# Gated selective-scan block with a top-3 mixture-of-experts feed-forward

A Trainium2 kernel in raw Bass, and a series of changes to it. Each change is traced through the code, then its result is given.

For each batch the kernel projects a context, runs a short causal convolution, a selective scan over `DS` states and a gated residual, and then a feed-forward of one shared and seven routed experts. The first batch's front runs alone; afterwards the front of batch `m` is interleaved with the expert steps of batch `b` through the `between` and `after` callbacks. PE does projections, transposes and expert matmuls into PSUM, ACT the table functions and PSUM copies, and DVE the convolution taps, products and scans, while SP issues most of the DMAs. Buffers such as `u`, `dA`, `st` and the `ps_mid` banks are reused throughout. Counting semaphores such as `mid_done`, `mid_read`, `conv_done`, `ut_done` and `in_staged` order such reuses by exact counts.

## The inputs

The reference program's inputs, by name, type and shape:

~~~text
x: float32 [4, 512, 512]
ctx_1024: float32 [4, 512, 256]
g_xattn: float32 [1]
g_ffn: float32 [1]
L0_xattn_in_proj_w: float32 [512, 256]
L0_xattn_conv_w: float32 [512, 4]
L0_xattn_conv_b: float32 [512]
L0_xattn_x_proj_w: float32 [48, 512]
L0_xattn_dt_proj_w: float32 [512, 16]
L0_xattn_dt_proj_b: float32 [512]
L0_xattn_A_log: float32 [512, 16]
L0_xattn_D: float32 [512]
L0_ffn_W1: float32 [7, 512, 512]
L0_ffn_Wg: float32 [7, 512, 512]
L0_ffn_W2: float32 [7, 512, 512]
L0_ffn_Ws1: float32 [512, 512]
L0_ffn_Wsg: float32 [512, 512]
L0_ffn_Ws2: float32 [512, 512]
L0_ffn_gate_w: float32 [512, 7]
L0_ffn_gate_b: float32 [7]
L0_ffn_biases: float32 [7]
~~~

## The kernel

This version passes the check below. Parts that the changes do not touch are left out, as marked.

~~~python
from contextlib import ExitStack
import concourse.bass as bass
from concourse import mybir
F32 = mybir.dt.float32
F32R = mybir.dt.float32r
ALU = mybir.AluOpType
ACT = mybir.ActivationFunctionType
AX_X = mybir.AxisListType.X
P = 128
NAMES = ["x", "ctxT", "g_xattn", "g_ffn", "in_wT", "conv_w", "conv_b", "xproj_wT", "dt_wT", "dt_b", "A_log", "D",
         "W1", "Wg", "W2", "Ws1", "Wsg", "Ws2", "gate_w", "gate_b", "biases", "ident", "earlier"]
def gated_block(nc, t, out):
    NB, L, DI = t["x"].shape
    DM = t["ctxT"].shape[1]
    NE = t["W1"].shape[0]
    DS = t["A_log"].shape[1]
    DC = t["conv_w"].shape[1]
    DR = t["dt_wT"].shape[0]
    XP = DR + 2 * DS
    TOP_K = 3
    EPS = 1e-5
    T = DI // P
    KM = DM // P
    STEPS = NE + 1
    assert L == DI and t["W1"].shape[1:] == (DI, DI)
    assert DS == 16 and NE == 7 and NB >= 3
    xd_dram = nc.dram_tensor("xd_scratch", (NB, 2 * DS, L), F32, kind="Internal").ap()
    xin_dram = nc.dram_tensor("xin_scratch", (NB, P, T, L), F32, kind="Internal").ap()
    split_dram = nc.dram_tensor("split_scratch", (STEPS, 3, P, T, 2 * DI), F32, kind="Internal").ap()
    with ExitStack() as ctx:
        def sb(name, shape, dt=F32):
            return ctx.enter_context(nc.sbuf_tensor(name, shape, dt))
        def sem(name):
            return ctx.enter_context(nc.semaphore(name))
# ... lines 35 to 59 left out
        y_rows = sb("y_rows", [P, T, DI])
        z2 = sb("z2", [P, T, L])
        x1 = z2
        x_rows = delta
        xdbl = sb("xdbl", [XP, L])
# ... lines 65 to 73 left out
        rstd = sb("rstd", [P, T])
        acc = sb("acc", [P, T, DI])
        x_hi = sb("x_hi", [P, T, L], F32R)
        x_lo = sb("x_lo", [P, T, L], F32R)
        h_tmp = [sb(f"h_tmp{i}", [P, L]) for i in range(2)]
        h_hi = sb("h_hi", [P, T, L], F32R)
        h_lo = sb("h_lo", [P, T, L], F32R)
        w_raw = [sb(f"w{n}_raw", [P, T, DI]) for n in "1g2"]
        w_split = [sb(f"w{n}_split", [P, T, 2 * DI], F32R) for n in "1g2"]
        logits = sb("logits", [P, T, NE])
        lmax = sb("lmax", [P, T])
        probs = sb("probs", [P, T, NE])
        psum_ = sb("psum_", [P, T])
        biased = sb("biased", [P, T, NE])
        pause = sb("pause", [P, 1])
        rank = sb("rank", [P, T, NE])
        coef = sb("coef", [P, T, NE])
        next_ctxT = acc[:, 0:KM]
        ps_h1 = [ctx.enter_context(nc.psum_tensor(f"ps_h1{i}", [P, L], F32)) for i in range(2)]
        ps_hg = ctx.enter_context(nc.psum_tensor("ps_hg", [P, L], F32))
        ps_y = [ctx.enter_context(nc.psum_tensor(f"ps_y{i}", [P, L], F32)) for i in range(3)]
        ps_mid = [ctx.enter_context(nc.psum_tensor(f"ps_mid{i}", [P, L], F32)) for i in range(2)]
        conv_ps = [ps_h1[0], ps_h1[1], ps_hg, ps_y[0]]
        first_y = conv_ps
        staged = [acc[:, KM + i, :] for i in range(2)]
        conv_ld = sem("conv_ld")
        const_ld = sem("const_ld")
        setup_v = sem("setup_v")
        setup_a = sem("setup_a")
        ctx_ld = sem("ctx_ld")
        next_ctx_ld = sem("next_ctx_ld")
        xz_ld = sem("xz_ld")
        xres_ld = sem("xres_ld")
        bc_ld0 = sem("bc_ld0")
        bc_ld1 = sem("bc_ld1")
        in_w_ld = sem("in_w_ld")
        warm = sem("warm")
        in_staged = sem("in_staged")
        xin_st = [sem(f"xin_st{i}") for i in range(2)]
        xin_ld = sem("xin_ld")
# ... lines 114 to 169 left out
        RING = len(bc_ld)
# ... lines 171 to 176 left out
        WARM_START, WARM_CONV, WARM_NORM = 9, 5, 20
        NCONV = 2
        NCONST = 12
        AHEAD = 2
        def some(count):
            return not (isinstance(count, int) and count <= 0)
        def half(w, j, low):
# ... lines 184 to 190 left out
        FRONT = ["xproj", "init0", "dt0", "init1", "dt1", "ccols", "dt2", "init2", "dt3", "init3", "z0", "z1", "z2", "z3"]
        FIRST_FRONT = ["xproj", "dt0", "dt1", "dt2", "dt3", "ccols", "z0", "z1", "z2", "z3"]
        MID_FIRST = len(FIRST_FRONT) + T * DS + T
        MID_TURN = len(FRONT) + T * DS + T + 2
# ... lines 195 to 213 left out
        def _(sp):
# ... lines 215 to 228 left out
            def load_xin(m):
                sp.wait_ge(scan_done, 2 * (DS * m - 1))
                sp.dma_start(dA[0][:], xin_dram[bass.ds(m, 1)].rearrange("a p t l -> p (a t) l")).then_inc(xin_ld, 16)
            def load_x(m):
                if some(m):
                    sp.wait_ge(scan_done, 2 * DS * m)
                sp.dma_start(dA[1][:], t["x"][bass.ds(m, 1)].rearrange("a (i p) d -> p (a i) d", p=P)).then_inc(xz_ld, 16)
            def load_x_rows(m):
                sp.wait_ge(da_ready, T * DS * (m + 1))
                sp.dma_start(x_rows[:], t["x"][bass.ds(m, 1)].rearrange("a (i p) d -> p (a i) d", p=P)).then_inc(xres_ld, 16)
            def store_xd(m):
                sp.wait_ge(*taken(m, front_place(m, "xproj")))
                sp.dma_start(xd_dram[bass.ds(m, 1)].rearrange("a r l -> (a r) l"), xdbl[DR:XP, :]).then_inc(xd_st, 16)
            def load_b(m, n):
# ... lines 243 to 248 left out
            def load_matrix(w, name, hi, lo, step, e):
                if some(step):
                    sp.wait_ge(hi, T * step)
                    sp.wait_ge(lo, T * step)
                src = t[name] if e is None else t[name][bass.ds(e, 1)].rearrange("a d h -> (a d) h")
                sp.dma_start(w_raw[w][:], src.rearrange("(k p) h -> p k h", p=P)).then_inc(raw_ld[w], 16)
# ... lines 255 to 259 left out
            def store_part(w, step, j):
                hi, lo = ((w1h, w1l), (wgh, wgl), (w2h, w2l))[w]
                sp.wait_ge(hi, T * step + j + 1)
                sp.wait_ge(lo, T * step + j + 1)
                dst = split_dram[bass.ds(step, 1)][:, w, :, j, :].rearrange("a p c -> (a p) c")
                sp.dma_start(dst, w_split[w][:, j, :].bitcast(F32)).then_inc(split_st[w][j], 16)
            def store_up(step, tiles=range(T)):
                for j in tiles:
                    store_part(0, step, j)
                    store_part(1, step, j)
# ... lines 270 to 294 left out
            load_x(0)
            load_up(0, None)
            load_down(0, None)
            load_ctx(2)
            store_xd(0)
            load_b(0, 0)
            load_b(0, 1)
            load_ctx(3)
            for n in range(RING, DS):
                load_b(0, n)
                q = n - 4
                if 0 <= q < 3 * T:
                    store_part(q // T, 0, q % T)
                    if q % T == T - 1:
                        load_matrix(q // T, ("W1", "Wg", "W2")[q // T], *((w1h, w1l), (wgh, wgl), (w2h, w2l))[q // T], 1, 0)
            load_x_rows(0)
            for i in range(2):
                sp.wait_ge(xin_st[i], 16 * (NB - 1) * T // 2)
            load_xin(1)
            load_x(1)
            store_up(1, (0, 1, 2))
            store_xd(1)
            load_b(1, 0)
            load_b(1, 1)
            store_up(1, (3,))
            load_up(2, 1)
            store_down(1)
            load_down(2, 1)
            store_up(2)
            load_up(3, 2)
            load_b(1, 2)
            for e in range(2, NE):
                n = 3 * (e - 2) + RING + 1
                store_down(e)
                load_down(e + 1, e)
# ... lines 330 to 338 left out
            load_xin(2)
            load_x_rows(1)
            load_x(2)
            store_down(NE)
# ... lines 343 to 380 left out
        def _(pe):
# ... lines 382 to 385 left out
            def keep_warm(count, bank):
                for _ in range(count):
                    pe.matmul(bank[:], gw_hi[:, 0, :], gw_hi[:].rearrange("p k e -> p (k e)"),
                              start=True, stop=True).then_inc(warm, 1)
            def in_proj(m, et, part=range(KM)):
                context = next_ctxT if m % 2 else ctxT
                if m == 0:
                    bank = conv_ps[et]
                else:
                    bank = ps_y[1 + et % 2]
                    if T * (m - 1) + et >= 2 and 0 in part:
                        pe.wait_ge(in_staged, T * (m - 1) + et - 1)
                    if et == 0 and 0 in part:
                        if m % 2:
                            pe.wait_ge(next_ctx_ld, 16 * ((m + 1) // 2))
                        else:
                            pe.wait_ge(ctx_ld, 16 * (m // 2 + 1))
                for k in part:
                    mm = pe.matmul(bank[:], in_w[:, k, et * P:(et + 1) * P], context[:, k, :],
                                   start=k == 0, stop=k == KM - 1)
                if KM - 1 in part:
                    mm.then_inc(inproj_done, 1)
            def mid_free(bank, before):
                if some(before):
                    pe.wait_ge(mid_read[bank], before)
            def front(m, *names):
                for name in names:
                    bank, before = mid(m, front_place(m, name))
                    ps, kind, i = ps_mid[bank], name.rstrip("0123"), int(name[-1]) if name[-1] in "0123" else 0
                    mid_free(bank, before)
                    if kind == "xproj":
                        for et in range(T):
                            pe.wait_ge(u_ready, T * m + et + 1)
                            mm = pe.matmul(ps[0:XP, :], xproj_w[:, et, :], u[:, et, :], start=et == 0, stop=et == T - 1)
                    elif kind == "init":
                        for et in range(T):
                            mm = pe.matmul(ps[:, et * P:(et + 1) * P], u[:, et, i * P:(i + 1) * P], diag_D[:, et, :],
                                           start=True, stop=True)
                    elif kind == "dt":
                        pe.wait_ge(*taken(m, front_place(m, "xproj")))
                        mm = pe.matmul(ps[:], dt_w[:, i * P:(i + 1) * P], xdbl[0:DR, :], start=True, stop=True)
                    elif kind == "ccols":
                        pe.wait_ge(*taken(m, front_place(m, "xproj")))
                        for i in range(T):
                            mm = pe.matmul(ps[:, i * DS:(i + 1) * DS], xdbl[0:XP, i * P:(i + 1) * P],
                                           ident[0:XP, XP - DS:XP], start=True, stop=True)
                    else:
                        pe.wait_ge(zn_ready, T * (m + 1))
                        for et in range(T):
                            mm = pe.transpose(ps[:, et * P:(et + 1) * P], dA[1][:, et, i * P:(i + 1) * P], ident[:])
                    mm.then_inc(mid_done[bank], 1)
            def first_init(i):
# ... lines 438 to 440 left out
                mm.then_inc(init_done, 1)
            def first_add(n, i):
                pe.wait_ge(*taken(0, sum_place(0, n, i)))
                pe.matmul(first_y[i][:], ident[:], y_rows[:, i, :], start=False, stop=n == DS - 1).then_inc(first_sum, 1)
            def state_to_rows(m, n, i):
                bank, before = mid(m, sum_place(m, n, i))
                pe.wait_ge(scan_done, 2 * (DS * m + n + 1))
                mid_free(bank, before)
                for et in range(T):
                    mm = pe.transpose(ps_mid[bank][:, et * P:(et + 1) * P], st[n % 2][:, et, i * P:(i + 1) * P], ident[:])
                mm.then_inc(mid_done[bank], 1)
# ... lines 452 to 459 left out
            def router_columns(b):
                bank, before = mid_router(b, 0)
                mid_free(bank, before)
                for k in range(T):
                    mm = three_passes(ps_mid[bank][:], [gw_hi[:, k, :], gw_lo[:, k, :]], [x_hi[:, k, :], x_lo[:, k, :]],
                                      ((0, 0), (0, 1), (1, 0)), k == 0, k == T - 1)
                mm.then_inc(mid_done[bank], 1)
            def router_rows(b):
                bank, before = mid_router(b, 1)
                pe.wait_ge(mid_read[0], mid_router(b, 0)[1] + 1)
                mid_free(bank, before)
                for i in range(T):
                    mm = pe.matmul(ps_mid[bank][:, i * 8:i * 8 + NE], logits_T[:, i * P:(i + 1) * P], ident[0:NE, 0:NE],
                                   start=True, stop=True)
                mm.then_inc(mid_done[bank], 1)
# ... lines 475 to 510 left out
            def step_(step, between=lambda g: None, before_down=None):
                for j in range(T):
# ... lines 513 to 515 left out
                    between(2 * j + 1)
                if some(step):
                    pe.wait_ge(acc_done, T * step)
                down_high(step, (0, 1))
# ... lines 520 to 529 left out
            def shared_step(b, m=None):
                def between(g):
                    if g == 1:
                        router_columns(b)
                    if g == 3:
                        router_rows(b)
                    if m is not None:
                        front(m, *{5: ("xproj", "init0"), 6: ("dt0", "init1"), 7: ("dt1", "ccols"), 8: ("dt2", "init2"),
                                   9: ("dt3", "init3"), 10: ("z0", "z1")}.get(g, ()))
                pe.wait_ge(*taken(b, column_place(b, T - 1)))
                step_(STEPS * b, between)
            def state_sums(m, first):
                def between(g):
                    n = first + g // T
                    if 0 <= n < DS:
                        state_to_rows(m, n, g % T)
                return between
            def batch(b, m):
                shared_step(b, m)
                step_(STEPS * b + 1, lambda g: front(m, *{4: ("z2",), 5: ("z3",)}.get(g, ())))
                for e in range(2, NE):
                    step_(STEPS * b + e, state_sums(m, 3 * (e - 2)))
                step_(STEPS * b + NE, state_sums(m, DS - 1))
                x2_to_columns(m)
            pe.wait_ge(setup_v, 1)
            keep_warm(WARM_START, ps_h1[0])
            pe.wait_ge(in_w_ld, 16)
            pe.wait_ge(ctx_ld, 16)
            for et in range(T):
                in_proj(0, et)
            for et in range(2):
                in_proj(1, et)
            pe.wait_ge(const_ld, 16 * NCONST)
            pe.wait_ge(setup_v, 2)
            keep_warm(WARM_CONV, ps_mid[0])
            front(0, "xproj", "dt0", "dt1", "dt2", "dt3")
            pe.wait_ge(setup_a, 2 + T)
            for i in range(T):
                first_init(i)
            front(0, "ccols", "z0")
            in_proj(1, 2)
            in_proj(1, 3)
            front(0, "z1", "z2", "z3")
            for et in range(AHEAD):
                in_proj(2, et)
            for n in range(DS):
                state_to_rows(0, n, 0)
                for i in range(1, T):
                    state_to_rows(0, n, i)
                    first_add(n, i - 1)
                first_add(n, T - 1)
                q = AHEAD + n // 2
                if q < 2 * T:
                    in_proj(2 + q // T, q % T, (n % 2,))
            pe.wait_ge(in_staged, T * (NB - 1))
            pe.wait_ge(setup_v, 8)
            keep_warm(WARM_NORM, ps_y[1])
            x2_to_columns(0)
            batch(0, 1)
            with pe.Fori(1, NB - 1) as b:
                batch(b, b + 1)
            shared_step(NB - 1)
            with pe.Fori(1, STEPS) as e:
                step_(STEPS * (NB - 1) + e)
        @block.scalar
        def _(act):
            first = [
                (conv_w[:], t["conv_w"].rearrange("(t p) c -> p t c", p=P)),
                (conv_b[:], t["conv_b"]),
            ]
# ... lines 600 to 605 left out
            ]
            def front_conv(m, tiles=range(T)):
                if some(m):
                    act.wait_ge(bmul_done, 2 * DS * m)
                if some(m):
                    act.wait_ge(xin_ld, 16 * m)
                for et in tiles:
                    if not some(m):
                        act.wait_ge(inproj_done, et + 1)
                    act.activation(u[:, et, :], conv_in(m, et), ACT.Identity, bias=conv_b[:, et:et + 1],
                                   scale=conv_w[:, et, DC - 1:DC]).then_inc(tap0_done, 1)
            def front_tanh(m, tiles=range(T)):
                if some(m):
                    act.wait_ge(scan_done, 2 * DS * m)
                for et in tiles:
                    if some(m):
                        act.wait_ge(conv_done, T * (DC - 1) * m + T * (DC - 2) + et + 1)
                    else:
                        act.wait_ge(conv_done, (DC - 1) * (et + 1))
                    act.activation(dA[0][:, et, :], u[:, et, :], ACT.Tanh, scale=0.5).then_inc(ut_done, 1)
            def front_z(m, tiles):
                if some(m):
                    act.wait_ge(acc_done, T * (STEPS * (m - 1) + 1))
                for i in tiles:
                    bank, before = mid(m, front_place(m, f"z{i}"))
                    act.wait_ge(mid_done[bank], before + 1)
                    act.activation(z2[:, i, :], ps_mid[bank][:], ACT.Tanh, scale=0.5).then_inc(zt_ready, 1)
            def front_init(m, i):
                if i == 0 and some(m):
                    act.wait_ge(x1_ready, T * m)
                bank, before = mid(m, front_place(m, f"init{i}"))
                act.wait_ge(mid_done[bank], before + 1)
                act.activation(y_rows[:, i, :], ps_mid[bank][:], ACT.Copy).then_inc(mid_read[bank], 1)
            def front_xd(m):
                bank, before = mid(m, front_place(m, "xproj"))
                act.wait_ge(mid_done[bank], before + 1)
                if some(m):
                    act.wait_ge(xd_st, 16 * m)
                act.activation(xdbl[:], ps_mid[bank][0:XP, :], ACT.Copy).then_inc(mid_read[bank], 1)
            def front_ccols(m):
                bank, before = mid(m, front_place(m, "ccols"))
# ... lines 647 to 649 left out
            def front_dt(m, et):
# ... lines 651 to 653 left out
                act.wait_ge(mid_done[bank], before + 1)
                act.activation(dA[0][:, et, :], ps_mid[bank][:], ACT.Abs, bias=dt_b[:, et:et + 1]).then_inc(dt_read, 1)
                act.activation(delta[:, et, :], ps_mid[bank][:], ACT.Relu, bias=dt_b[:, et:et + 1]).then_inc(mid_read[bank], 1)
                act.wait_ge(dt_read, T * m + et + 1)
                act.activation(dA[0][:, et, :], dA[0][:, et, :], ACT.Exp, scale=-1.0).then_inc(e_ready, 1)
# ... lines 659 to 665 left out
            def decay(m, n, et):
# ... lines 667 to 671 left out
                act.activation(dA[odd][:, et, 1:L], delta[:, et, 1:L], ACT.Exp,
                               scale=neg_A[:, et, n:n + 1]).then_inc(da_ready, 1)
            def decays(m, first, last):
                for q in range(first, last):
                    if q < T * DS:
                        decay(m, q // T, q % T)
            def first_scale(n, i):
# ... lines 679 to 681 left out
                act.wait_ge(mid_done[bank], before + 1)
                act.activation(y_rows[:, i, :], ps_mid[bank][:], ACT.Copy, scale=c_cols[:, i, n:n + 1]).then_inc(mid_read[bank], 1)
            def stage(m, et):
                bank, q = ps_y[1 + et % 2], T * (m - 1) + et
                if q >= 2:
                    act.wait_ge(xin_st[et % 2], 16 * (q // 2))
                act.wait_ge(inproj_done, T * m + et + 1)
                act.activation(staged[et % 2], bank[:], ACT.Copy).then_inc(in_staged, 1)
                act.wait_ge(in_staged, q + 1)
                act.dma_start(xin_dram[m][:, et, :], staged[et % 2]).then_inc(xin_st[et % 2], 16)
            def x_high(m):
                for i in range(T):
                    bank, before = mid(m, column_place(m, i))
                    act.wait_ge(mid_done[bank], before + 1)
                    ps = ps_mid[bank][:].rearrange("p (k l) -> p k l", k=T)
                    act.activation(x_hi[:, :, i * P:(i + 1) * P], ps, ACT.Copy).then_inc(xh_ready, 1)
# ... lines 698 to 700 left out
            def router_columns(b):
                bank, before = mid_router(b, 0)
                act.wait_ge(mid_done[bank], before + 1)
                act.wait_ge(xd_st, 16 * (b + 1))
                act.activation(logits_T[:], ps_mid[bank][0:NE, :], ACT.Copy).then_inc(mid_read[bank], 1)
            def router_rows(b):
                bank, before = mid_router(b, 1)
                act.wait_ge(mid_done[bank], before + 1)
                if some(b):
                    act.wait_ge(r_exp, b)
                ps = ps_mid[bank][:, 0:8 * T].rearrange("p (i e) -> p i e", e=8)[:, :, 0:NE]
                act.activation(logits[:], ps, ACT.Copy).then_inc(mid_read[bank], 1)
            def split_hi(step, w, name, j):
                act.wait_ge(raw_ld[w], 16 * (step + 1))
                if some(step):
                    act.wait_ge(split_st[w][j], 16 * step)
                sel = (slice(None), slice(None), slice(j * P, (j + 1) * P)) if w < 2 else (slice(None), j)
# ... lines 718 to 734 left out
            def split_down(step, tiles=range(T)):
                for j in tiles:
                    split_hi(step, 2, w2h, j)
            def down(step):
                act.wait_ge(y_done, T * (step + 1))
                split_down(step + 1)
            def first_round(step):
                return isinstance(step, int) and step < STEPS
            def shared_step(b, m=None):
                def between(j):
                    if j == 3 and m is not None:
                        front_dt(m, 0)
                        front_init(m, 1)
                def after(j):
                    if j == 0:
                        if some(b) and m is not None:
                            front_tanh(m)
                        router_columns(b)
                    if j == 1:
                        if b == 0:
                            front_tanh(m)
                        router_rows(b)
                    if m is None:
                        return
                    if j == 2:
                        front_xd(m)
                        front_init(m, 0)
                    if j == 3:
                        front_dt(m, 1)
                        front_ccols(m)
                        for et in range(2, T):
                            front_dt(m, et)
                            front_init(m, et)
                        front_ln(m, range(T))
                up(STEPS * b, between, first_round(STEPS * b), after)
                if first_round(STEPS * b):
                    down(STEPS * b)
            def routed_step(step, after=None):
                up(step, None, first_round(step + 1), after)
                if first_round(step + 1):
                    down(step)
            def batch(b, m):
                def first_routed(j):
                    if j == 0:
                        router_exp(b)
                        front_z(m, (0, 1))
                    if j == 1:
                        decays(m, 0, 2)
                    if j == 2:
                        front_z(m, (2, 3))
                        decays(m, 2, T)
                    if j == 3:
                        decays(m, T, 2 * T)
                if some(b):
                    store_out(b - 1)
                x_high(b)
                if b == 0:
                    front_conv(m)
                shared_step(b, m)
                routed_step(STEPS * b + 1, first_routed)
                for e in range(2, NE):
                    ahead = T * (3 * (e - 2) + 2)
                    routed_step(STEPS * b + e, lambda j: decays(m, ahead + 3 * j, ahead + 3 * (j + 1)))
                routed_step(STEPS * b + NE, lambda j: front_conv(m + 1) if j == T - 1 and m + 1 < NB else None)
            def store_out(b):
                act.wait_ge(acc_done, T * STEPS * (b + 1))
                act.dma_start(out[bass.ds(b, 1)].rearrange("a (i p) d -> p (a i) d", p=P), acc[:]).then_inc(out_st, 16)
            act.dma_start(in_w[:], t["in_wT"].rearrange("(k p) e -> p k e", p=P)).then_inc(in_w_ld, 16)
            for dst, src in first:
                act.dma_start(dst, src).then_inc(conv_ld, 16)
            for dst, src in small:
                act.dma_start(dst, src).then_inc(const_ld, 16)
            act.wait_ge(conv_ld, 16 * NCONV)
            front_conv(0, (0, 1))
            front_tanh(0, (0,))
            front_conv(0, (2,))
            front_tanh(0, (1,))
            front_conv(0, (3,))
            act.wait_ge(const_ld, 16 * NCONST)
            act.activation(gate_tanh[:], gates[:], ACT.Tanh).then_inc(setup_a, 1)
            act.activation(neg_A[:], neg_A[:], ACT.Exp).then_inc(setup_a, 1)
            front_tanh(0, (2,))
            stage(1, 0)
            front_tanh(0, (3,))
            act.wait_ge(setup_v, 3)
            for et in range(T):
                act.activation(diag_D[:, et, :], ident[:], ACT.Copy, scale=half_D[:, et:et + 1]).then_inc(setup_a, 1)
            front_xd(0)
            stage(1, 1)
            for et in range(T):
                front_dt(0, et)
            front_ccols(0)
            front_ln(0, range(T))
            decays(0, 0, T)
            stage(1, 2)
            front_z(0, (0, 1))
            stage(1, 3)
            front_z(0, (2, 3))
            decays(0, T, 2 * T)
            for et in range(AHEAD):
                stage(2, et)
            for n in range(DS):
                decays(0, T * (n + 2), T * (n + 2) + 2)
                for i in range(T):
                    first_scale(n, i)
                decays(0, T * (n + 2) + 2, T * (n + 3))
                if n < 3 * T:
                    split_hi(0, n // T, (w1h, wgh, w2h)[n // T], n % T)
                q = AHEAD + n // 2
                if n % 2 and q < 2 * T:
                    stage(2 + q // T, q % T)
            for b in range(NB - 1):
                batch(b, b + 1)
            store_out(NB - 2)
            x_high(NB - 1)
            shared_step(NB - 1)
            router_exp(NB - 1)
# ... lines 852 to 854 left out
        def _(dve):
            def front_conv(m, taps):
                for k in taps:
                    back_ = DC - 1 - k
                    for et in range(T):
                        if k == 0:
                            dve.wait_ge(tap0_done, T * m + et + 1)
                        else:
                            dve.wait_ge(conv_done, T * (DC - 1) * m + T * (k - 1) + et + 1)
                        dve.scalar_tensor_tensor(out=u[:, et, back_:L], in0=conv_in(m, et)[:, 0:L - back_],
                                                 scalar=conv_w[:, et, k:k + 1], in1=u[:, et, back_:L],
                                                 op0=ALU.mult, op1=ALU.add).then_inc(conv_done, 1)
            def first_conv(et):
                for k in range(DC - 1):
                    back_ = DC - 1 - k
                    if k == 0:
                        dve.wait_ge(tap0_done, et + 1)
                    else:
                        dve.wait_ge(conv_done, (DC - 1) * et + k)
                    dve.scalar_tensor_tensor(out=u[:, et, back_:L], in0=conv_in(0, et)[:, 0:L - back_],
                                             scalar=conv_w[:, et, k:k + 1], in1=u[:, et, back_:L],
                                             op0=ALU.mult, op1=ALU.add).then_inc(conv_done, 1)
            def first_silu(et):
                dve.wait_ge(ut_done, et + 1)
                dve.scalar_tensor_tensor(out=u[:, et, :], in0=dA[0][:, et, :], scalar=1.0, in1=u[:, et, :],
                                         op0=ALU.add, op1=ALU.mult).then_inc(u_ready, 1)
# ... lines 881 to 885 left out
            def front_silu(m):
                for et in range(T):
                    dve.wait_ge(ut_done, T * m + et + 1)
                    dve.scalar_tensor_tensor(out=u[:, et, :], in0=dA[0][:, et, :], scalar=1.0, in1=u[:, et, :],
                                             op0=ALU.add, op1=ALU.mult).then_inc(u_ready, 1)
            def mean_and_var(m, stat_done, var_done):
                dve.wait_ge(stat_done, T * (m + 1))
                dve.memset(pause[:], 0.0)
                for i in range(T):
                    last = dve.bn_aggr(mv[:, i, :], bn[:, i, :])
                last.then_inc(mv_done, 1)
                dve.wait_ge(mv_done, 2 * m + (1 if stat_done is zstat else 2))
                dve.tensor_scalar(var_eps[:], mv[:, :, 1], EPS, None, ALU.add).then_inc(var_done, 1)
            def front_z_stats(m, tiles):
                dve.wait_ge(xz_ld, 16 * (m + 1))
                for i in tiles:
                    dve.bn_stats(bn[:, i, :], dA[1][:, i, :]).then_inc(zstat, 1)
            def front_zn(m):
                dve.wait_ge(zrstd, m + 1)
                for i in range(T):
                    dve.tensor_scalar(dA[1][:, i, :], dA[1][:, i, :], mv[:, i, 0:1], rstd[:, i:i + 1],
                                      ALU.subtract, ALU.mult).then_inc(zn_ready, 1)
# ... lines 908 to 919 left out
            def front_carry(m, tiles):
                for et in tiles:
                    dve.wait_ge(e_ready, T * m + et + 1)
                    dve.tensor_scalar(st[1][:, et, :], dA[0][:, et, :], 1.0, None, ALU.add).then_inc(carry1, 1)
                for et in tiles:
                    dve.wait_ge(carry1, T * m + et + 1)
                    dve.scalar_tensor_tensor(out=st[1][:, et, :], in0=st[1][:, et, :], scalar=-1.0, in1=dA[0][:, et, :],
                                             op0=ALU.add, op1=ALU.subtract).then_inc(carry2, 1)
                for et in tiles:
                    dve.wait_ge(carry2, T * m + et + 1)
                    dve.wait_ge(*taken(m, front_place(m, f"dt{et}")))
                    dve.tensor_tensor(delta[:, et, :], delta[:, et, :], st[1][:, et, :], ALU.subtract).then_inc(carry3, 1)
# ... lines 932 to 937 left out
            def front_du(m):
# ... lines 939 to 941 left out
                else:
                    dve.wait_ge(init_done, T)
                dve.wait_ge(*taken(m, front_place(m, "xproj")))
                dve.scalar_tensor_tensor(out=u[:], in0=delta[:], scalar=0.5, in1=u[:],
                                         op0=ALU.mult, op1=ALU.mult).then_inc(du_ready, 1)
# ... lines 947 to 974 left out
            def first_make_y():
                for i in range(T):
                    dve.wait_ge(first_sum, T * (DS - 1) + i + 1)
                    dve.scalar_tensor_tensor(out=y_rows[:, i, :], in0=first_y[i][:], scalar=half_tgx[:, 0:1],
                                             in1=z2[:, i, :], op0=ALU.mult, op1=ALU.mult).then_inc(y_ready, 1)
            def make_y(m, tiles):
                for i in tiles:
                    bank, before = mid(m, sum_place(m, DS - 1, i))
                    dve.wait_ge(mid_read[bank], before + 1)
                    dve.scalar_tensor_tensor(out=y_rows[:, i, :], in0=y_rows[:, i, :], scalar=half_tgx[:, 0:1],
                                             in1=z2[:, i, :], op0=ALU.mult, op1=ALU.mult).then_inc(y_ready, 1)
            def residual(m, tiles):
                dve.wait_ge(xres_ld, 16 * (m + 1))
# ... lines 988 to 998 left out
            def x_low(m):
                for i in range(T):
                    bank, before = mid(m, column_place(m, i))
                    dve.wait_ge(xh_ready, T * m + i + 1)
                    cols = slice(i * P, (i + 1) * P)
                    dve.tensor_tensor(x_lo[:, :, cols], ps_mid[bank][:].rearrange("p (k l) -> p k l", k=T),
                                      x_hi[:, :, cols].bitcast(F32), ALU.subtract).then_inc(mid_read[bank], 1)
# ... lines 1006 to 1050 left out
            def step_(step, e, between=lambda p: None):
                def add_out(i):
                    dve.wait_ge(y_done, T * step + i + 1)
                    if e is None:
                        scale, before = half_tgf[:, 0:1], x1
                    else:
                        dve.wait_ge(acc_done, T * step + i)
                        scale, before = coef[:, i, bass.ds(e, 1)], acc
                    dve.scalar_tensor_tensor(out=acc[:, i, :], in0=ps_y[i % 3][:], scalar=scale, in1=before[:, i, :],
                                             op0=ALU.mult, op1=ALU.add).then_inc(acc_done, 1)
                for j in range(T):
# ... lines 1062 to 1070 left out
                add_out(0)
                between(2 * T + 1)
                add_out(1)
                between(2 * T + 2)
                add_out(2)
                between(2 * T + 3)
                add_out(3)
            dve.memset(ones[:], 1.0)
            dve.memset(gw_hi[:].bitcast(F32), 0.0)
            dve.memset(gw_lo[:].bitcast(F32), 0.0)
            dve.memset(minus_half[:], -0.5).then_inc(setup_v, 1)
            first_conv(0)
            first_conv(1)
            dve.wait_ge(const_ld, 16 * NCONST)
            dve.wait_ge(setup_v, 1)
            dve.tensor_scalar(xproj_w[:], xproj_w[:], 0.5, None, ALU.mult).then_inc(setup_v, 1)
            dve.tensor_scalar(half_D[:], half_D[:], 0.5, None, ALU.mult).then_inc(setup_v, 1)
            first_silu(0)
            first_conv(2)
            first_silu(1)
            first_conv(3)
            first_silu(2)
            first_silu(3)
            front_z_stats(0, range(T))
            mean_and_var(0, zstat, zvar)
            dve.wait_ge(warm, WARM_START + WARM_CONV)
            dve.tensor_copy(gw_hi[:, :, 0:NE], gw_raw[:]).then_inc(setup_v, 1)
            dve.wait_ge(setup_v, 4)
            dve.tensor_tensor(gw_lo[:, :, 0:NE], gw_raw[:], gw_hi[:, :, 0:NE].bitcast(F32), ALU.subtract).then_inc(setup_v, 1)
            dve.wait_ge(setup_a, 2)
            dve.tensor_scalar(half_tgf[:], gate_tanh[:, 1:2], 0.5, None, ALU.mult).then_inc(setup_v, 1)
            dve.tensor_scalar(neg_A[:], neg_A[:], -1.0, None, ALU.mult).then_inc(setup_v, 1)
            dve.tensor_scalar(half_tgx[:], gate_tanh[:, 0:1], 0.5, None, ALU.mult).then_inc(setup_v, 1)
            dve.wait_ge(setup_v, 8)
            front_zn(0)
            front_carry(0, (0, 1))
            front_carry(0, (2, 3))
            front_delta(0)
            front_du(0)
            bmul(0, 0, 0)
            bmul(0, 0, 1)
# ... lines 1112 to 1118 left out
                    bank, before = mid(0, sum_place(0, n - 2, T - 1))
                    dve.wait_ge(mid_done[bank], before + 1)
                for h in range(2):
                    bmul(0, n, h)
                for h in range(2):
                    scan(0, n, h)
                if n <= 3 * T:
                    first_low((n - 1) // T, (n - 1) % T)
            first_make_y()
            residual(0, range(T))
            mean_and_var(0, x2stat, x2var)
            make_x2(0)
            def batch(b, m):
                x_low(b)
                def shared(p):
                    late = 2 if b == 0 else 0
                    if late and p < late:
                        front_conv(m, (p,))
                    if p == late:
                        front_conv(m, (DC - 2,))
                    if p == late + 1:
                        front_silu(m)
                    if p == late + 2:
                        front_z_stats(m, range(T))
                    if p == late + 3:
                        mean_and_var(m, zstat, zvar)
                    if p == late + 5:
                        front_zn(m)
                    if p == 8:
                        front_carry(m, (0, 1))
                    if p == 10:
                        front_carry(m, (2, 3))
                    if p == 11:
                        front_delta(m)
                        front_du(m)
                def first_routed(p):
                    if p == 1:
                        router(b, 0)
                    if p == 3:
                        front_z2(m, (0, 1))
                    if p == 5:
                        router(b, 1)
                    if p == 7:
                        front_z2(m, (2, 3))
                        front_zero(m, 1)
                    if p >= 2 * T:
                        slot(m, 0, p % T)
                def last(p):
                    slot(m, DS + p // T, p % T) if p <= T else None
                    if p == T:
                        make_y(m, (0, 1))
                    if p == T + 1:
                        make_y(m, (2, 3))
                    if p == T + 2:
                        residual(m, (0, 1))
                    if p == T + 3:
                        residual(m, (2, 3))
                    if p == 2 * T:
                        mean_and_var(m, x2stat, x2var)
                    if p == 2 * T + 1:
                        make_x2(m)
                    if p == 2 * T + 2 and m + 1 < NB:
                        front_conv(m + 1, (0,))
                    if p == 2 * T + 3 and m + 1 < NB:
                        front_conv(m + 1, (1,))
                step_(STEPS * b, None, shared)
                step_(STEPS * b + 1, 0, first_routed)
                for e in range(2, NE):
                    step_(STEPS * b + e, e - 1, lambda p: slot(m, 3 * (e - 2) + 1 + p // T, p % T))
                step_(STEPS * b + NE, NE - 1, last)
# ... lines 1189 to 1230 left out
            def batch(b, m):
                split = isinstance(b, int) and b == 0
                step_(STEPS * b, split, lambda j: power(zvar, zrstd, m) if j == 1 else None)
                if split:
                    for e in range(1, NE):
                        step_(STEPS * b + e, split)
                else:
                    with pool.Fori(1, NE) as e:
                        step_(STEPS * b + e)
                step_(STEPS * b + NE)
                power(x2var, x2rstd, m)
                pool.wait_ge(out_st, 16 * (b + 1))
# ... lines 1243 to 1250 left out
def kernel(**inputs):
# ... lines 1252 to 1268 left out
    for name in NAMES:
        a = np.ascontiguousarray(arrays[name])
        fed[f"in_{name}_dram"] = a
        args[name] = nc.dram_tensor(f"in_{name}_dram", a.shape, mybir.dt.from_np(a.dtype), kind="ExternalInput").ap()
    out = nc.dram_tensor("out_dram", g["x"].shape, F32, kind="ExternalOutput").ap()
# ... lines 1274 to 1276 left out
~~~

## The check

Each version is built for the chip and then run in the instruction-level simulator with its race detector on. The run must end, and the outputs must be finite and agree with the reference within bounds. A version can fail by a data race (a PSUM bank conflict among them), a semaphore race, a deadlock, NaN or inf, wrong values, a read of memory that it has not written, or a refusal by the build. The simulator fills memory that was never written with NaN and refuses most reads of bytes that still belong to an earlier tile.

## Change 1, to the kernel above

~~~diff
--- before.py
+++ after.py
@@ -307,10 +307,10 @@
                     store_part(q // T, 0, q % T)
                     if q % T == T - 1:
                         load_matrix(q // T, ("W1", "Wg", "W2")[q // T], *((w1h, w1l), (wgh, wgl), (w2h, w2l))[q // T], 1, 0)
-            load_x_rows(0)
             for i in range(2):
                 sp.wait_ge(xin_st[i], 16 * (NB - 1) * T // 2)
             load_xin(1)
+            load_x_rows(0)
             load_x(1)
             store_up(1, (0, 1, 2))
             store_xd(1)
@@ -747,12 +747,10 @@
                         front_init(m, 1)
                 def after(j):
                     if j == 0:
-                        if some(b) and m is not None:
+                        if m is not None:
                             front_tanh(m)
                         router_columns(b)
                     if j == 1:
-                        if b == 0:
-                            front_tanh(m)
                         router_rows(b)
                     if m is None:
                         return
@@ -1083,6 +1081,7 @@
             first_conv(1)
             dve.wait_ge(const_ld, 16 * NCONST)
             dve.wait_ge(setup_v, 1)
+            dve.wait_ge(warm, WARM_START)
             dve.tensor_scalar(xproj_w[:], xproj_w[:], 0.5, None, ALU.mult).then_inc(setup_v, 1)
             dve.tensor_scalar(half_D[:], half_D[:], 0.5, None, ALU.mult).then_inc(setup_v, 1)
             first_silu(0)
@@ -1131,18 +1130,15 @@
             def batch(b, m):
                 x_low(b)
                 def shared(p):
-                    late = 2 if b == 0 else 0
-                    if late and p < late:
-                        front_conv(m, (p,))
-                    if p == late:
-                        front_conv(m, (DC - 2,))
-                    if p == late + 1:
+                    if p == 0:
+                        front_conv(m, range(DC - 1) if b == 0 else (DC - 2,))
+                    if p == 1:
                         front_silu(m)
-                    if p == late + 2:
+                    if p == 2:
                         front_z_stats(m, range(T))
-                    if p == late + 3:
+                    if p == 3:
                         mean_and_var(m, zstat, zvar)
-                    if p == late + 5:
+                    if p == 5:
                         front_zn(m)
                     if p == 8:
                         front_carry(m, (0, 1))
~~~

The change moves `load_x_rows(0)` after `load_xin(1)`, runs the conv, tanh and silu work for batch 1 earlier in batch 0's shared step, and adds a wait on `warm` before `xproj_w` is scaled. Two things are to be checked: whether the earlier waits on `conv_done` and `ut_done` can be met without a cycle, and whether `warm` reaches `WARM_START` without needing a later `setup_v` increment.

In batch 0 DVE runs all taps of `front_conv(1, range(DC - 1))` at p == 0. Tap 0 waits for `tap0_done` 5 to 8, which ACT gives in `front_conv(m)` ahead of `shared_step`. Taps 1 and 2 wait for `conv_done` 13 to 20, counts of DVE's own earlier taps, so `conv_done` reaches 24 without any tanh. `front_tanh(1)` waits for 21 to 24 and `scan_done` 32, and lifts `ut_done` to 8. `front_silu(1)` awaits that at p == 1, behind the taps. The input comes from `load_xin(1)`, which needs `scan_done` 30 and the `xin_st` stores, and nothing from `load_x_rows(0)`. `residual(0, range(T))`, which awaits the moved rows, stands on DVE behind all scans of batch 0. The chain runs one way, from tap 0 to silu, and the later batches already run the last tap at p == 0, tanh at j == 0 and silu at p == 1.

PE's first wait is `setup_v` 1, which the memset of `minus_half` gives. The nine matmuls of `keep_warm(WARM_START, ps_h1[0])` follow at once, each adding 1 to `warm`. DVE's new wait asks for exactly 9. The next `setup_v` count, from scaling `xproj_w`, is awaited by PE only after `in_proj(1, 1)`, when the nine are already issued. No circle forms at either place.

Verdict: it passes the check.

Result: the version passed the check.

## Change 2, on top of change 1

~~~diff
--- before.py
+++ after.py
@@ -751,6 +751,8 @@
                             front_tanh(m)
                         router_columns(b)
                     if j == 1:
+                        if b == 0:
+                            front_tanh(m)
                         router_rows(b)
                     if m is None:
                         return
@@ -785,8 +787,8 @@
                         decays(m, T, 2 * T)
                 if some(b):
                     store_out(b - 1)
-                x_high(b)
-                if b == 0:
+                else:
+                    x_high(0)
                     front_conv(m)
                 shared_step(b, m)
                 routed_step(STEPS * b + 1, first_routed)
@@ -794,6 +796,7 @@
                     ahead = T * (3 * (e - 2) + 2)
                     routed_step(STEPS * b + e, lambda j: decays(m, ahead + 3 * j, ahead + 3 * (j + 1)))
                 routed_step(STEPS * b + NE, lambda j: front_conv(m + 1) if j == T - 1 and m + 1 < NB else None)
+                x_high(m)
             def store_out(b):
                 act.wait_ge(acc_done, T * STEPS * (b + 1))
                 act.dma_start(out[bass.ds(b, 1)].rearrange("a (i p) d -> p (a i) d", p=P), acc[:]).then_inc(out_st, 16)
@@ -1081,7 +1084,6 @@
             first_conv(1)
             dve.wait_ge(const_ld, 16 * NCONST)
             dve.wait_ge(setup_v, 1)
-            dve.wait_ge(warm, WARM_START)
             dve.tensor_scalar(xproj_w[:], xproj_w[:], 0.5, None, ALU.mult).then_inc(setup_v, 1)
             dve.tensor_scalar(half_D[:], half_D[:], 0.5, None, ALU.mult).then_inc(setup_v, 1)
             first_silu(0)
~~~

The change adds a `front_tanh(m)` call at `j == 1` for batch 0, puts `x_high(m)` at the end of `batch`, and removes the wait for `WARM_START`. Two things are to be checked: whether `front_tanh` raises `ut_done` exactly `T` times per batch and reads `u` before `front_silu` changes it, and whether `x_high` runs exactly once for each batch, `NB - 1` included.

Each call `front_tanh(m)` raises `ut_done` by T = 4. It already runs at j == 0 of every `batch` call, and the diff adds a second call at j == 1 for b == 0. That call's waits, `scan_done` 32 and `conv_done` 24, were met by the first, so nothing in it asks whether `front_silu(1)` has rewritten `u`. After batch 0 `ut_done` is 4 + 4 + 4 = 12 where 8 was due.

In `batch(1, 2)` DVE writes `u` in `front_conv(2, (DC - 2,))` at p == 0, then runs `front_silu(2)`, which awaits `ut_done` 9 to 12. The surplus meets these waits before `front_tanh(2)`, and with it the tanh's own wait on `conv_done` 33, has run. Silu reads `u` behind the tap that wrote it, with no wait on that tap's count; the Trainium skill's page "VectorE: DVE Perf Modes" says that AWS's compiler treats a same-engine read-after-write as needing a semaphore. This is a data race on `u`.

`x_high(m)` at the end of `batch` covers 1 to NB - 1, yet `x_high(NB - 1)` after the loop remains, so `x_high` runs twice for that batch. This fault comes after batch 1's.

Verdict: it fails with a data race.

Result: the version failed with a data race.

~~~text
RaceCondition: Single-core race (core 0)
READ(u) without proper synchronization with prior op WRITE(u) which is DVE instruction #504, but this READ is only synchronized with DVE instructions through #503.
Prior Instruction I-9982 : DVE TensorScalarPtr wait:S[conv_done]>=29 out=[dt.float32@u_set+1:[[2048, 128], [1, 511]]] in=[dt.float32@dA0_set:[[2048, 128], [1, 511]], dt.float32@conv_w_set+2:[[16, 128], [1, 1]], dt.float32@u_set+1:[[2048, 128], [1, 511]]] op0=AluOpType.mult reverse0=False op1=AluOpType.add reverse1=False apply_transpose=False is_tensor_scalar_addr=False is_scalar_tensor_tensor=True is_tensor_tensor_scan=False negate_second_output=False  update:S[conv_done]++1
[cut]
~~~

## Change 3, on top of change 1

~~~diff
--- before.py
+++ after.py
@@ -826,9 +826,9 @@
             decays(0, 0, T)
             stage(1, 2)
             front_z(0, (0, 1))
+            decays(0, T, 2 * T)
             stage(1, 3)
             front_z(0, (2, 3))
-            decays(0, T, 2 * T)
             for et in range(AHEAD):
                 stage(2, et)
             for n in range(DS):
@@ -1092,7 +1092,6 @@
             first_silu(3)
             front_z_stats(0, range(T))
             mean_and_var(0, zstat, zvar)
-            dve.wait_ge(warm, WARM_START + WARM_CONV)
             dve.tensor_copy(gw_hi[:, :, 0:NE], gw_raw[:]).then_inc(setup_v, 1)
             dve.wait_ge(setup_v, 4)
             dve.tensor_tensor(gw_lo[:, :, 0:NE], gw_raw[:], gw_hi[:, :, 0:NE].bitcast(F32), ALU.subtract).then_inc(setup_v, 1)
~~~

The change puts `decays(0, T, 2 * T)` before `stage(1, 3)` and removes the wait on `warm` that stood before the copy into `gw_hi`. Two things are to be checked: whether the copy into `gw_hi` is ordered after the last matmul of `keep_warm(WARM_CONV, ps_mid[0])`, and whether `decays(0, T, 2 * T)` writes `dA[1]` only after the `z2` and `z3` transposes read it.

Every `keep_warm` matmul reads `gw_hi` as both operands. PE issues 9 for WARM_START, eight for `in_proj(0, et)`, four for `in_proj(1, 0)` and `in_proj(1, 1)`, then the 5 for WARM_CONV. Before the copy into `gw_hi`, the remaining wait on `warm` covers the first 9. The wait that reaches furthest is `ut_done` 4: `front_tanh(0, (3,))` follows `stage(1, 0)` on ACT, whose wait is `inproj_done` 5, so `in_proj(1, 0)`. `zstat` and `mv_done` are DVE's own counts. Nothing covers the last five matmuls, so the copy may write `gw_hi` while they read it: a data race. The warm-up products in `ps_mid[0]` are never read, so no output depends on them; the check refuses the unordered pair.

`decays(0, T, 2 * T)` now stands ahead of `front_z(0, (2, 3))`, whose `mid_done` waits put ACT's writes of `dA[1]` behind `z2` and `z3`; `front_z(0, (0, 1))` covers only the first two. The left-out lines of `decay` decide what follows from that, but it is met later, since the transposes await `zn_ready` 4 from `front_zn(0)`, behind the copy on DVE.

Verdict: it fails with a data race.

Result: the version failed with a data race.

~~~text
RaceCondition: Single-core race (core 0)
WRITE(gw_hi) without proper synchronization with prior op READ(gw_hi) which is PE instruction #26, but this WRITE is only synchronized with PE instructions through #19.
Prior Instruction I-1285 :  PE Matmult out=[dt.float32@ps_mid0_set:[[512, 128], [1, 512]]] in=[dt.float32r@gw_hi_set:[[512, 128], [1, 512]], dt.float32r@gw_hi_set:[[512, 128], [1, 128]]] start_tensor_calc=True stop_tensor_calc=True tile_size=(128, 128) tile_position=(0, 0)  update:S[warm]++1
Current Instruction I-8899 : DVE TensorCopy out=[dt.float32r@gw_hi_set:[[512, 128], [128, 4], [1, 7]]] in=[dt.float32@gw_raw_set:[[28, 128], [1, 28]]]  update:S[setup_v]++1
~~~
